# A change to a kernel

A Trainium2 kernel in Tile. Each change is traced through the code before it is run; then its result is given, and at the end why.

## The inputs

From the reference program:

~~~python
kernel_name = 'mk_decoder_postln_d2_seqx_r4_6b3a0f'
~~~

The reference program's inputs, by name, type and shape:

~~~text
x: float32 [16, 512, 256]
ctx_1024: float32 [16, 64, 256]
mask_1x1xSxS2_fk1: float32 [1, 1, 512, 64]
mask_BxS2_ik0: int32 [16, 64]
L0_attn_Wqkv: float32 [768, 256]
L0_attn_Wout: float32 [256, 256]
L0_attn_alpha: float32 [16, 8]
L0_attn_beta: float32 [16, 8]
L0_xattn_wq_w: float32 [256, 256]
L0_xattn_wq_b: float32 [256]
L0_xattn_wk_w: float32 [256, 256]
L0_xattn_wk_b: float32 [256]
L0_xattn_wv_w: float32 [256, 256]
L0_xattn_wv_b: float32 [256]
L0_xattn_wo_w: float32 [256, 256]
L0_xattn_wo_b: float32 [256]
L0_ffn_router_w: float32 [256, 8]
L0_ffn_router_b: float32 [8]
L0_ffn_routed_w1: float32 [8, 256, 128]
L0_ffn_routed_w3: float32 [8, 256, 128]
L0_ffn_routed_w2: float32 [8, 128, 256]
L0_ffn_shared_w1: float32 [2, 256, 128]
L0_ffn_shared_w3: float32 [2, 256, 128]
L0_ffn_shared_w2: float32 [2, 128, 256]
L1_attn_wq_lat: float32 [256, 64]
L1_attn_wk_lat: float32 [256, 64]
L1_attn_wv_lat: float32 [256, 64]
L1_attn_wq_heads: float32 [64, 256]
L1_attn_wk_heads: float32 [64, 256]
L1_attn_wv_heads: float32 [64, 256]
L1_attn_w_proj: float32 [256, 256]
L1_attn_b_proj: float32 [256]
L1_xattn_Wq: float32 [256, 256]
L1_xattn_bq: float32 [256]
L1_xattn_Wk: float32 [256, 256]
L1_xattn_bk: float32 [256]
L1_xattn_Wv: float32 [256, 256]
L1_xattn_bv: float32 [256]
L1_xattn_Wo: float32 [256, 256]
L1_xattn_bo: float32 [256]
L1_ffn_W1: float32 [256, 1024]
L1_ffn_b1: float32 [1024]
L1_ffn_quantum_phases: float32 [1024]
L1_ffn_quantum_weights_real: float32 [1024]
L1_ffn_quantum_weights_imag: float32 [1024]
L1_ffn_W2: float32 [1024, 256]
L1_ffn_b2: float32 [256]
~~~

## The kernel

This version passes the check below. Parts that the changes do not touch are left out, as marked.

~~~python
from contextlib import ExitStack
import numpy as np
import concourse.bass as bass
import concourse.tile as tile
from concourse import mybir
from concourse._compat import with_exitstack
from concourse.masks import make_identity
F32 = mybir.dt.float32
I32 = mybir.dt.int32
BF16 = mybir.dt.bfloat16
AF = mybir.ActivationFunctionType
ALU = mybir.AluOpType
AX = mybir.AxisListType
P = 128
D = 256
NC = D // P
S = 512
NT = S // P
H = 16
HD = 16
SK = 64
NG = 4
NE, NSH = 8, 2
DFF = 1024
NF = DFF // P
EPS = 1e-5
MASKED = -1e30
LOWEST = -3e38
ROUND = 12582912.0
TWO_PI = float(np.float32(6.283185))
INV_2PI = float(1.0 / (2.0 * np.pi))
PI_1 = 6.28125
PI_2 = 0.0019350051879882812
PI_3 = float(2.0 * np.pi - PI_1 - PI_2)
@with_exitstack
def decoder_kernel(ctx: ExitStack, tc: tile.TileContext, a: dict, out: bass.AP):
# ... lines 37 to 46 stand in the diff
    small = ctx.enter_context(tc.tile_pool(name="small", bufs=4))
    PS = bass.MemoryType.PSUM
# ... lines 49 to 60 stand in the diff
        return dpool.tile(shape, F32, tag="d4", name=name)
    queues = [nc.sync, nc.scalar]
    n_loads = [0]
    def load(dst, src):
        n_loads[0] += 1
        queues[n_loads[0] % 2].dma_start(dst, src)
    def load_x(b):
        x = xpool.tile([P, NT, D], F32, tag="x", name="x")
# ... lines 69 to 75 stand in the diff
        return c, mi
    def weight(name, cols):
        w = const.tile([P, NC, cols], F32, tag=name, name=name)
        load(w, a[name].rearrange("(c p) n -> p c n", p=P))
        return w
    def column(name, n):
        w = const.tile([P, n], F32, tag=name, name=name)
        with nc.allow_non_contiguous_dma(reason="a short vector, once"):
            load(w, a[name].rearrange("(c p) -> p c", p=P))
        return w
    def row(name, n):
        w = const.tile([P, n], F32, tag=name, name=name)
        load(w, a[name].partition_broadcast(P))
        return w
    nxt = load_x(0), *load_ctx(0)
    ident = const.tile([P, P], F32, tag="ident", name="ident")
    make_identity(nc, ident)
    wqk0 = weight("wqk0", 2 * NG * P)
    qfeat = const.tile([P, S], F32, tag="qfeat", name="qfeat")
    load(qfeat, a["qfeat"])
    kmat = const.tile([P, NG * P], F32, tag="kmat", name="kmat")
    load(kmat, a["kalpha"])
    for name, op in (("kbeta", ALU.add), ("kbeta_n", ALU.subtract)):
        part = d4([P, NG * P], name)
        load(part, a[name])
        nc.vector.tensor_tensor(kmat, kmat, part, op)
    wv0 = weight("wv0", D)
    wout0 = weight("wout0", D)
    cmask = const.tile([P, S], F32, tag="cmask", name="cmask")
    nc.gpsimd.memset(cmask, 0.0)
    nc.gpsimd.affine_select(
        out=cmask[:, S - P :], in_=cmask[:, S - P :], compare_op=ALU.is_ge,
        fill=MASKED, base=0, pattern=[[-1, P]], channel_multiplier=1,
    )
    vp = const.tile([P, NT, H, 2 * HD], F32, tag="vp", name="vp")
    nc.gpsimd.memset(vp, 1.0)
    parts = const.tile([P, NT, NG, 32], BF16, tag="parts", name="parts")
    whole = const.tile([P, NT, NG, 32], F32, tag="whole", name="whole")
    nc.gpsimd.memset(parts, 0.0)
    nc.gpsimd.memset(whole, 0.0)
    ident16 = const.tile([P, P], BF16, tag="ident16", name="ident16")
    nc.vector.tensor_copy(ident16, ident)
    ones16 = const.tile([P, P], BF16, tag="ones16", name="ones16")
    nc.gpsimd.memset(ones16, 1.0)
    onerow = const.tile([P, 1], F32, tag="onerow", name="onerow")
    load(onerow, a["onerow"])
    wq_x0 = weight("L0_xattn_wq_w", D)
    wk_x0 = weight("L0_xattn_wk_w", D)
    wv_x0 = weight("L0_xattn_wv_w", D)
    wo_x0 = weight("L0_xattn_wo_w", D)
    bq_x0 = column("L0_xattn_wq_b", NC)
    bk_x0 = column("L0_xattn_wk_b", NC)
    bv_x0 = row("L0_xattn_wv_b", D)
    bo_x0 = row("L0_xattn_wo_b", D)
    mask0 = const.tile([P, NT, SK], F32, tag="mask0", name="mask0")
    load(mask0, a["mask_1x1xSxS2_fk1"][0, 0].rearrange("(t p) k -> p t k", p=P))
    nc.vector.tensor_scalar(mask0, mask0, -1e9, None, ALU.mult)
    hmask = const.tile([P, H // NC], F32, tag="hmask", name="hmask")
# ... lines 134 to 139 left out
    w1 = const.tile([P, NX, NC, P], F32, tag="w1", name="w1")
    w3 = const.tile([P, NX, NC, P], F32, tag="w3", name="w3")
    w2 = const.tile([P, NX, D], F32, tag="w2", name="w2")
    for kind, lo, hi in (("shared", NE, NX), ("routed", 0, NE)):
        for e in range(lo, hi):
            for w, n in ((w1, "w1"), (w3, "w3")):
                load(w[:, e], a[f"L0_ffn_{kind}_{n}"][e - lo].rearrange("(c p) h -> p c h", p=P))
        load(w2[:, lo:hi], a[f"L0_ffn_{kind}_w2"].rearrange("e p d -> p e d"))
    prio = const.tile([P, NE], F32, tag="prio", name="prio")
    load(prio, a["prio"])
    wlat = const.tile([P, NC, 3, 64], F32, tag="wlat", name="wlat")
    for n, name in enumerate(("wq_lat", "wk_lat", "wv_lat")):
        load(wlat[:, :, n], a[f"L1_attn_{name}"].rearrange("(c p) n -> p c n", p=P))
    wqk1 = const.tile([P, NG * P], F32, tag="wqk1", name="wqk1")
    load(wqk1, a["wqk1"])
    wv1 = const.tile([64, D], F32, tag="wv1", name="wv1")
    load(wv1, a["L1_attn_wv_heads"])
    wproj = weight("L1_attn_w_proj", D)
    bproj = row("L1_attn_b_proj", D)
    wq_x1 = weight("L1_xattn_Wq", D)
    wk_x1 = weight("L1_xattn_Wk", D)
    wv_x1 = weight("L1_xattn_Wv", D)
    wo_x1 = weight("L1_xattn_Wo", D)
    bq_x1 = column("L1_xattn_bq", NC)
    bk_x1 = column("L1_xattn_bk", NC)
    bv_x1 = row("L1_xattn_bv", D)
    bo_x1 = row("L1_xattn_bo", D)
    ff1 = weight("L1_ffn_W1", DFF)
    ff2 = const.tile([P, NF, D], F32, tag="ff2", name="ff2")
    load(ff2, a["L1_ffn_W2"].rearrange("(f p) d -> p f d", p=P))
    b1 = column("L1_ffn_b1", NF)
    b2 = row("L1_ffn_b2", D)
    theta = column("L1_ffn_quantum_phases", NF)
    w_re = column("L1_ffn_quantum_weights_real", NF)
    w_im = column("L1_ffn_quantum_weights_imag", NF)
    minus_half = const.tile([P, NT], F32, tag="minus_half", name="minus_half")
    nc.gpsimd.memset(minus_half, -0.5)
    def rounded(dst, src):
        nc.vector.tensor_scalar(dst, src, ROUND, -ROUND, ALU.add, ALU.add)
    def vec(name):
        return const.tile([P, NF], F32, tag=name, name=name)
    turns, kk, sin_t, cos_t, coef, shift = map(vec, ("turns", "kk", "sin_t", "cos_t", "coef", "shift"))
    nc.vector.tensor_scalar(kk, theta, INV_2PI, None, ALU.mult)
    rounded(kk, kk)
    nc.vector.scalar_tensor_tensor(turns, kk, -PI_1, theta, ALU.mult, ALU.add)
    nc.vector.scalar_tensor_tensor(turns, kk, -PI_2, turns, ALU.mult, ALU.add)
    nc.vector.scalar_tensor_tensor(turns, kk, -PI_3, turns, ALU.mult, ALU.add)
    nc.vector.tensor_scalar(turns, turns, INV_2PI, None, ALU.mult)
    rounded(kk, turns)
    nc.vector.tensor_tensor(turns, turns, kk, ALU.subtract)
    nc.scalar.activation(sin_t, turns, AF.Sin, scale=TWO_PI)
    nc.vector.tensor_scalar(cos_t, turns, 0.25, None, ALU.add)
    rounded(kk, cos_t)
    nc.vector.tensor_tensor(cos_t, cos_t, kk, ALU.subtract)
    nc.scalar.activation(cos_t, cos_t, AF.Sin, scale=TWO_PI)
    nc.vector.tensor_tensor(cos_t, cos_t, w_re, ALU.mult)
    nc.vector.tensor_tensor(sin_t, sin_t, w_im, ALU.mult)
    nc.vector.tensor_tensor(coef, cos_t, sin_t, ALU.add)
# ... lines 198 to 217 stand in the diff
    def layernorm(x, t0, n):
        st = small.tile([P, n, 6], F32, tag=f"st{n}", name="st")
        mv = small.tile([P, n, 2], F32, tag=f"mv{n}", name="mv")
        rs = small.tile([P, n], F32, tag=f"rs{n}", name="rs")
        for t in range(n):
            nc.vector.bn_stats(st[:, t], x[:, t0 + t])
            nc.vector.bn_aggr(mv[:, t], st[:, t])
        nc.vector.tensor_scalar(rs, mv[:, :, 1], EPS, None, ALU.add)
        nc.gpsimd.tensor_tensor(rs, rs, minus_half[:, :n], ALU.pow)
        for t in range(n):
# ... lines 228 to 242 stand in the diff
        nc.vector.tensor_reduce(mx, t, AX.X, ALU.max)
        nc.vector.tensor_tensor(t, t, mx.unsqueeze(2).to_broadcast([P, n, SK]), ALU.subtract)
        nc.scalar.activation(t, t, AF.Exp)
        nc.vector.tensor_reduce(sm, t, AX.X, ALU.add)
        nc.vector.reciprocal(sm, sm)
        nc.gpsimd.tensor_tensor(t, t, sm.unsqueeze(2).to_broadcast([P, n, SK]), ALU.mult)
# ... lines 249 to 286 stand in the diff
                )
            if exact:
                nc.vector.tensor_tensor(q, p, q, ALU.add)
            else:
# ... lines 291 to 349 stand in the diff
            nc.vector.tensor_tensor(
                y[:, :, g * 64 : (g + 1) * 64].rearrange("p i (j d) -> p i j d", d=HD),
                p4[:, :, :, :HD],
# ... lines 353 to 436 stand in the diff
        q = d4([P, NC, S], "q")
        for m in range(NC):
# ... lines 439 to 448 stand in the diff
        p = pd()
        for m in range(NC):
            at = slice(m * SK, (m + 1) * SK)
            mm_chunks(p[:, at], lambda c: wk_x0[:, c, m * P : (m + 1) * P], lambda c: cT[:, c])
            nc.vector.scalar_tensor_tensor(
                kbd[:, m],
                p[:, at].unsqueeze(1).to_broadcast([P, H // NC, SK]),
                bk_x0[:, m : m + 1],
                hmask.unsqueeze(2).to_broadcast([P, H // NC, SK]),
# ... lines 458 to 464 stand in the diff
            mm_chunks(p[half * SK : (half + 1) * SK, :D], lambda c: cT[:, c], lambda c: wv_x0[:, c])
        nc.vector.tensor_tensor(vbd, p[:, :D], bv_x0, ALU.add)
        vbd3 = vbd.rearrange("p (n d) -> p n d", d=2 * HD)
# ... lines 468 to 480 stand in the diff
                    e[:, m * 8 : (m + 1) * 8],
                    p.rearrange("p (h k) -> p h k", k=SK),
                    HD**-0.5,
                    mask0[:, t].unsqueeze(1).to_broadcast([P, 8, SK]),
# ... lines 485 to 492 stand in the diff
            o = pd()
            for hb in range(2):
# ... lines 495 to 528 stand in the diff
        def wide(v):
            return v.unsqueeze(2).to_broadcast([P, NT, NE])
        logits = vec("logits")
        p = pd()
        for t in range(NT):
            mm_chunks(p[:, t * NE : (t + 1) * NE], lambda c: xT[:, c, t * P : (t + 1) * P], lambda c: router_w[:, c])
        nc.vector.tensor_tensor(
            logits,
            p[:, : NT * NE].rearrange("p (t e) -> p t e", e=NE),
# ... lines 538 to 544 stand in the diff
            nc.vector.tensor_reduce(top, logits, AX.X, ALU.max)
            nc.vector.tensor_tensor(pick, logits, wide(top), ALU.is_equal)
            nc.vector.tensor_tensor(pick, pick, prio.unsqueeze(1).to_broadcast([P, NT, NE]), ALU.mult)
            nc.vector.tensor_reduce(at, pick, AX.X, ALU.max)
            nc.vector.tensor_tensor(pick, pick, wide(at), ALU.is_equal)
            if n == 0:
                nc.vector.scalar_tensor_tensor(logits, pick, LOWEST, logits, ALU.mult, ALU.add)
            tops.append(top)
            picks.append(pick)
        second, first = vec("second", 1), vec("first", 1)
        nc.vector.tensor_tensor(second, tops[1], tops[0], ALU.subtract)
        nc.scalar.activation(second, second, AF.Exp)
        nc.vector.tensor_scalar(first, second, 1.0, None, ALU.add)
        nc.vector.reciprocal(first, first)
        nc.vector.tensor_tensor(second, second, first, ALU.mult)
        gates = picks[0]
        nc.vector.tensor_tensor(gates, gates, wide(first), ALU.mult)
        nc.vector.tensor_tensor(picks[1], picks[1], wide(second), ALU.mult)
        nc.vector.tensor_tensor(gates, gates, picks[1], ALU.add)
        def hidden(e):
            gate = pd()
            mm_chunks(gate, lambda c: w1[:, e, c], lambda c: xT[:, c])
# ... lines 567 to 603 stand in the diff
        nc.vector.tensor_scalar(keep, mi, 0.0, None, ALU.not_equal)
        nc.vector.tensor_scalar(neg, keep, 10000.0, -10000.0, ALU.mult, ALU.add)
        kT = cpool.tile([P, NC, SK], F32, tag="kT", name="kT")
        p = pd()
        for m in range(NC):
# ... lines 609 to 666 stand in the diff
                mm_chunks(p, lambda c: ff1[:, c, f * P : (f + 1) * P], lambda c: xT[:, c])
                if f % 2 == 0:
                    pair = d4([P, 2, S], "act")
                acts[f] = pair[:, f % 2]
                nc.scalar.activation(acts[f], p, AF.Identity, bias=b1[:, f : f + 1])
                v = u[:, f - f0]
                k = ppool.tile([P, S], F32, tag="h", name="k", bufs=3)
                nc.gpsimd.tensor_scalar(
                    v, acts[f], 0.1 * INV_2PI, turns[:, f : f + 1], ALU.mult, ALU.add
# ... lines 676 to 689 stand in the diff
        state[b] = x, c, mi
        if b + 1 < B:
            state["in", b + 1] = load_x(b + 1), *load_ctx(b + 1)
        yield from attention0(x)
    def layer0_d(b):
# ... lines 695 to 701 stand in the diff
        yield from attention1(state[b][0])
    def layer1_d(b):
# ... lines 704 to 726 stand in the diff
    for b in range(1, B):
        mixed(a1(b - 1), d0(b))
        mixed(a0(b + 1) if b + 1 < B else a1(b), d1(b - 1))
    if B == 1:
        mixed(a1(0))
    mixed(d1(B - 1))
def _laid_out(i):
    z = np.zeros
    a = {k: np.asarray(v) for k, v in i.items() if not k.startswith("L0_attn_")}
    for k in ("L1_attn_wq_heads", "L1_attn_wk_heads"):
        del a[k]
    wqkv = np.asarray(i["L0_attn_Wqkv"]).T
    qk = z((D, 2, H, 32), np.float32)
    qk[:, :, :, :HD] = wqkv[:, : 2 * D].reshape(D, 2, H, HD)
    a["wqk0"] = qk.reshape(D, -1)
    a["wv0"] = wqkv[:, 2 * D :]
    a["wout0"] = np.asarray(i["L0_attn_Wout"]).T
    heads = z((2, 64, H, 32), np.float32)
    heads[0, :, :, :HD] = np.asarray(i["L1_attn_wq_heads"]).reshape(64, H, HD)
    heads[1, :, :, :HD] = np.asarray(i["L1_attn_wk_heads"]).reshape(64, H, HD)
    a["wqk1"] = heads.reshape(P, -1)
    R = HD // 2
    omega = 10000.0 ** (-2.0 * np.arange(R) / HD)
    angle = omega[:, None] * np.arange(S)[None, :]
    trig = z((4, 32, S), np.float32)
    trig[:, 16:24], trig[:, 24:32] = np.cos(angle), np.sin(angle)
    a["qfeat"] = trig.reshape(P, S)
    alpha, beta = np.asarray(i["L0_attn_alpha"]), np.asarray(i["L0_attn_beta"])
    ka, kb, kn = (z((P, H, 32), np.float32) for _ in range(3))
    for r in range(R):
        cos, sin = 16 + r, 24 + r
        ka[cos, :, cos] = ka[sin, :, sin] = alpha[:, r]
        kb[cos, :, sin] = kn[sin, :, cos] = beta[:, r]
    a["kalpha"], a["kbeta"], a["kbeta_n"] = (k.reshape(P, -1) for k in (ka, kb, kn))
    p = np.arange(P)
    a["hmask"] = (p[:, None] // HD == np.arange(H // NC)[None, :]).astype(np.float32)
    a["vmask"] = (p[:, None] // SK == np.arange(2 * HD)[None, :] // HD).astype(np.float32)
    a["onerow"] = (p % 32 == HD).astype(np.float32)[:, None]
    a["prio"] = np.tile(np.arange(NE, 0, -1, dtype=np.float32), (P, 1))
    return {k: np.ascontiguousarray(v) for k, v in a.items()}
def kernel(**inputs):
    import concourse.bacc as bacc
    from concourse.bass_utils import run_bass_kernel_spmd
    nc = bacc.Bacc("TRN2", target_bir_lowering=False, num_devices=1)
    arrays, aps = {}, {}
    for name, v in _laid_out(inputs).items():
        arrays[f"in_{name}"] = v
        aps[name] = nc.dram_tensor(f"in_{name}", v.shape, mybir.dt.from_np(v.dtype), kind="ExternalInput").ap()
    shape = tuple(inputs["x"].shape)
    out = nc.dram_tensor("out_x", shape, F32, kind="ExternalOutput").ap()
# ... lines 777 to 780 left out
~~~

## The check

Each version is built for the chip and then run in the instruction-level simulator with its race detector on. The run must end, and the outputs must be finite and agree with the reference within bounds. A version can fail by a data race, a semaphore race, a deadlock, NaN or inf, wrong values, a read of memory that it has not written, or a refusal by the build. The simulator fills memory that was never written with NaN and refuses most reads of bytes that still belong to an earlier tile. Tile gives a tile its slot at its first write; tiles of one tag take their slots in the order in which the code first writes them, while other ready work may be reordered; a deadlock over slots is found when the kernel is built. The race detector takes semaphore waits and drains, with what follows from them, as order. Queue order serves between TensorE's matmuls and transposes, except in the row-tile case below; on another engine it does not order a compute instruction's write after an earlier compute instruction's read, whatever the distance. It also counts as data races, when nothing orders them, two engines on one PSUM bank and 32-partition quadrant, reads included; two matmuls from different row tiles of one tiling mode into one bank and quadrant; and two Pool instructions in which different Q7 cores both read or both write the same 16 partitions, the cores being counted from each operand's start partition. A wait on an engine's compute instruction covers its earlier compute instructions. Most reads of SBUF or PSUM bytes last written under another tensor's name are refused, padding included.

## Change 1, to the kernel above

~~~diff
--- before.py
+++ after.py
@@ -37,10 +37,10 @@
     nc = tc.nc
     B = a["x"].shape[0]
     const = ctx.enter_context(tc.tile_pool(name="const", bufs=1))
-    xpool = ctx.enter_context(tc.tile_pool(name="xpool", bufs=4))
+    xpool = ctx.enter_context(tc.tile_pool(name="xpool", bufs=3))
     apool = ctx.enter_context(tc.tile_pool(name="apool", bufs=2))
     qkpool = ctx.enter_context(tc.tile_pool(name="qkpool", bufs=3))
-    ppool = ctx.enter_context(tc.tile_pool(name="ppool", bufs=5))
+    ppool = ctx.enter_context(tc.tile_pool(name="ppool", bufs=8))
     dpool = ctx.enter_context(tc.tile_pool(name="dpool", bufs=6))
     upool = ctx.enter_context(tc.tile_pool(name="upool", bufs=1))
     cpool = ctx.enter_context(tc.tile_pool(name="cpool", bufs=1))
@@ -49,12 +49,12 @@
     ps_a = ctx.enter_context(tc.tile_pool(name="ps_a", bufs=4, space=PS))
     ps_o = ctx.enter_context(tc.tile_pool(name="ps_o", bufs=1, space=PS))
     ps_d = ctx.enter_context(tc.tile_pool(name="ps_d", bufs=3, space=PS))
-    def pa(dtype=F32):
-        return ps_a.tile([P, 512], dtype, tag="pa", name="pa")
+    def pa():
+        return ps_a.tile([P, 512], F32, tag="pa", name="pa")
     def po():
         return ps_o.tile([P, 512], F32, tag="po", name="po")
-    def pd():
-        return ps_d.tile([P, 512], F32, tag="pd", name="pd")
+    def pd(dtype=F32):
+        return ps_d.tile([P, 512], dtype, tag="pd", name="pd")
     def a4(shape, name):
         return apool.tile(shape, F32, tag="a4", name=name)
     def d4(shape, name):
@@ -69,7 +69,7 @@
         nc.sync.dma_start(x, a["x"][b].rearrange("(t p) d -> p t d", p=P))
         return x
     def load_ctx(b):
-        c = cpool.tile([SK, D], F32, tag="ctx", name="ctx", bufs=2)
+        c = cpool.tile([SK, D], F32, tag="ctx", name="ctx", bufs=1)
         nc.sync.dma_start(c, a["ctx_1024"][b])
         mi = cpool.tile([P, SK], I32, tag="mi", name="mi", bufs=4)
         nc.sync.dma_start(mi, a["mask_BxS2_ik0"][b].partition_broadcast(P))
@@ -198,20 +198,24 @@
     nc.vector.tensor_tensor(coef, coef, w_im, ALU.mult)
     nc.vector.tensor_scalar(coef, coef, 0.1, None, ALU.mult)
     nc.vector.scalar_tensor_tensor(shift, b1, 0.1 * INV_2PI, turns, ALU.mult, ALU.add)
+    def mm(*args, **kw):
+        tc.keep_in_program_order(nc.tensor.matmul(*args, **kw))
+    def mt(*args):
+        tc.keep_in_program_order(nc.tensor.transpose(*args))
     def mm_chunks(dst, lhs, rhs, n=NC):
         for c in range(n):
-            nc.tensor.matmul(dst, lhs(c), rhs(c), start=(c == 0), stop=(c == n - 1))
-    def features(x, new, psum):
+            mm(dst, lhs(c), rhs(c), start=(c == 0), stop=(c == n - 1))
+    def features(x, new):
         xT = new([P, NC, S], "xT")
         for c in range(NC):
-            p = psum()
+            p = pd()
             for t in range(NT):
-                nc.tensor.transpose(p[:, t * P : (t + 1) * P], x[:, t, c * P : (c + 1) * P], ident)
+                mt(p[:, t * P : (t + 1) * P], x[:, t, c * P : (c + 1) * P], ident)
             if c == 0:
                 nc.scalar.copy(xT[:, c], p)
             else:
                 nc.vector.tensor_copy(xT[:, c], p)
-            yield 0.5
+            yield 0.45, 1.2 * c
         return xT
     def add_bias(x, bias):
         nc.gpsimd.tensor_tensor(x, x, bias.unsqueeze(1).to_broadcast([P, NT, D]), ALU.add)
@@ -228,15 +232,15 @@
             nc.vector.tensor_scalar(
                 x[:, t0 + t], x[:, t0 + t], mv[:, t, 0:1], rs[:, t : t + 1], ALU.subtract, ALU.mult
             )
-    def project_norm(x, lhs, w, psum, n=NC):
+    def project_norm(x, lhs, w):
         for t0 in range(0, NT, 2):
-            p = psum().rearrange("p (t d) -> p t d", t=2)
+            p = pd().rearrange("p (t d) -> p t d", t=2)
             for t in range(2):
                 cols = slice((t0 + t) * P, (t0 + t + 1) * P)
-                mm_chunks(p[:, t], lambda c: lhs[c][:, cols], lambda c: w[:, c], n)
-                yield 0.43 * n
+                mm_chunks(p[:, t], lambda c: lhs[:, c, cols], lambda c: w[:, c])
             nc.vector.tensor_tensor(x[:, t0 : t0 + 2], p, x[:, t0 : t0 + 2], ALU.add)
             layernorm(x, t0, 2)
+            yield 1.7, 6.0 if t0 else 0.0
     def softmax(t, n, name):
         mx = small.tile([P, n], F32, tag=f"mx{n}", name=f"mx_{name}")
         sm = small.tile([P, n], F32, tag=f"sm{n}", name=f"sm_{name}")
@@ -249,38 +253,37 @@
     def causal_attention(queries_keys, exact):
         y = a4([P, NT, D], "y")
         groups = {}
-        def maxima(g, i):
-            if i == 0:
-                q, k = yield from queries_keys(g)
-                m = small.tile([P, NT, NG, 1], F32, tag="m", name="m")
-                groups[g] = dict(q=q, k=k, m=m)
+        wide_banks = [[(3, 0)], [(2, 0), (0, 384)], [(1, 0)]]
+        def maxima(g, w, pair):
             q, k, m = (groups[g][n] for n in "qkm")
-            kw = (i + 1) * P
-            banks = [pa() for _ in range(4)]
-            for j in range(4):
-                rows = slice(32 * j, 32 * j + 32)
-                nc.tensor.matmul(
-                    banks[j][:, :kw], q[rows, i * P : (i + 1) * P], k[rows, :kw], start=True, stop=True
-                )
-            for j in range(4):
-                junk = ppool.tile([P, S], BF16, tag="junk", name="junk", bufs=2)
-                nc.vector.tensor_tensor_reduce(
-                    out=junk[:, :kw], in0=banks[j][:, :kw], in1=cmask[:, S - kw :],
-                    scale=-1.0, scalar=-LOWEST, op0=ALU.add, op1=ALU.min, accum_out=m[:, i, j],
-                )
-            if i == NT - 1 and exact:
+            banks = [pa() for _ in range(2)]
+            for i, at in wide_banks[w]:
+                kw = (i + 1) * P
+                for j, p in zip(pair, banks):
+                    rows = slice(32 * j, 32 * j + 32)
+                    mm(p[:, at : at + kw], q[rows, i * P : (i + 1) * P], k[rows, :kw], start=True, stop=True)
+            for i, at in wide_banks[w]:
+                kw = (i + 1) * P
+                for j, p in zip(pair, banks):
+                    junk = ppool.tile([P, S], BF16, tag="junk", name="junk", bufs=1)
+                    nc.vector.tensor_tensor_reduce(
+                        out=junk[:, :kw], in0=p[:, at : at + kw], in1=cmask[:, S - kw :],
+                        scale=-1.0, scalar=-LOWEST, op0=ALU.add, op1=ALU.min, accum_out=m[:, i, j],
+                    )
+        def spread(g):
+            m = groups[g]["m"]
+            if exact:
                 nc.gpsimd.tensor_copy(whole[:, :, :, HD : HD + 1], m)
-            elif i == NT - 1:
-                for n in range(3):
-                    nc.gpsimd.tensor_copy(parts[:, :, :, n : n + 1], m)
-                    if n < 2:
-                        nc.gpsimd.tensor_tensor(m, m, parts[:, :, :, n : n + 1], ALU.subtract)
-            yield 0.25 * (i + 1)
+                return
+            for n in range(3):
+                nc.gpsimd.tensor_copy(parts[:, :, :, n : n + 1], m)
+                if n < 2:
+                    nc.gpsimd.tensor_tensor(m, m, parts[:, :, :, n : n + 1], ALU.subtract)
         def rows_of_maxima(g):
             q, wide = groups[g]["q"], whole if exact else parts
-            p = pa(F32 if exact else BF16)
+            p = pd(F32 if exact else BF16)
             for i in range(NT):
-                nc.tensor.transpose(
+                mt(
                     p[:, i * P : (i + 1) * P],
                     wide[:, i].rearrange("p j r -> p (j r)"),
                     ident if exact else ident16,
@@ -291,59 +294,63 @@
                 mrow = qkpool.tile([P, S], BF16, tag="mrow", name="mrow", bufs=2)
                 nc.scalar.copy(mrow, p)
                 groups[g]["mrow"] = mrow
-            yield 0.4
-        def exponentials(g, kb):
+        def exponentials(g, w, pair):
             q, k = groups[g]["q"], groups[g]["k"]
-            cols = slice(kb * P, S)
-            n = S - kb * P
-            banks = [pa() for _ in range(4)]
-            for j in range(4):
-                rows = slice(32 * j, 32 * j + 32)
-                nc.tensor.matmul(
-                    banks[j][:, :n], k[rows, kb * P : (kb + 1) * P], q[rows, cols],
-                    start=True, stop=exact,
-                )
+            banks = [pa() for _ in range(2)]
+            parts_of = [(NT - 1 - b, at) for b, at in wide_banks[w]]
+            for kb, at in parts_of:
+                n = S - kb * P
+                for j, p in zip(pair, banks):
+                    rows = slice(32 * j, 32 * j + 32)
+                    mm(
+                        p[:, at : at + n], k[rows, kb * P : (kb + 1) * P], q[rows, kb * P :],
+                        start=True, stop=exact,
+                    )
+            def less_maxima():
+                for kb, at in parts_of:
+                    n = S - kb * P
+                    for j, p in zip(pair, banks):
+                        rows = slice(32 * j, 32 * j + 3)
+                        mm(
+                            p[:, at : at + n], ones16[rows], groups[g]["mrow"][rows, kb * P :],
+                            start=False, stop=True,
+                        )
+            def finish():
+                width = sum(S - kb * P for kb, _ in parts_of)
+                for j, p in zip(pair, banks):
+                    e = ppool.tile([P, S], F32, tag="e", name="e")
+                    nc.scalar.activation(e[:, :width], p[:, :width], AF.Exp)
+                    for _, at in parts_of:
+                        nc.gpsimd.affine_select(
+                            out=e[:, at : at + P], in_=e[:, at : at + P], compare_op=ALU.is_ge,
+                            fill=0.0, base=0, pattern=[[1, P]], channel_multiplier=-1,
+                        )
+                    groups[g]["e", w, j] = e
             if not exact:
-                mrow = groups[g]["mrow"]
-                for j in range(4):
-                    rows = slice(32 * j, 32 * j + 3)
-                    nc.tensor.matmul(
-                        banks[j][:, :n], ones16[rows], mrow[rows, cols], start=False, stop=True
-                    )
-            es = []
-            for p in banks:
-                e = ppool.tile([P, S], F32, tag="e", name="e")
-                nc.scalar.activation(e[:, :n], p[:, :n], AF.Exp)
-                nc.gpsimd.affine_select(
-                    out=e[:, :P], in_=e[:, :P], compare_op=ALU.is_ge,
-                    fill=0.0, base=0, pattern=[[1, P]], channel_multiplier=-1,
-                )
-                es.append(e)
-            groups[g]["es", kb] = es
-            yield 0.3 * (NT - kb)
-        def values(g, kb):
-            if kb == 0:
+                less_maxima()
+            finish()
+        def values(g, w):
+            if w == 0:
                 groups[g]["o"] = po()
             o = groups[g]["o"]
-            cols = slice(kb * P, S)
-            n = S - kb * P
-            es = groups[g].pop(("es", kb))
-            for j in range(4):
-                nc.tensor.matmul(
-                    o[32 * j : 32 * j + 32, cols], vp[:, kb, 4 * g + j], es[j][:, :n],
-                    start=(kb == 0), stop=(kb == NT - 1),
-                )
-            yield 0.22 * (NT - kb)
-            if kb < NT - 1:
-                return
-            os = ppool.tile([P, S], F32, tag="os", name="os", bufs=1)
-            nc.scalar.copy(os, o)
-            groups[g]["os"] = os
+            es = [groups[g].pop(("e", w, j)) for j in range(4)]
+            for b, at in wide_banks[w]:
+                kb = NT - 1 - b
+                n = S - kb * P
+                for j in range(4):
+                    mm(
+                        o[32 * j : 32 * j + 32, kb * P :], vp[:, kb, 4 * g + j], es[j][:, at : at + n],
+                        start=(kb == 0), stop=(w == 2),
+                    )
+            if w == 2:
+                os = ppool.tile([P, S], F32, tag="os", name="os", bufs=1)
+                nc.scalar.copy(os, o)
+                groups[g]["os"] = os
         def divided(g):
             os = groups[g]["os"]
-            p = pa()
+            p = pd()
             for i in range(NT):
-                nc.tensor.transpose(p[:, i * P : (i + 1) * P], os[:, i * P : (i + 1) * P], ident)
+                mt(p[:, i * P : (i + 1) * P], os[:, i * P : (i + 1) * P], ident)
             p4 = p.rearrange("p (i j d) -> p i j d", j=NG, d=2 * HD)
             r = small.tile([P, NT, NG, 1], F32, tag="r", name="r")
             nc.vector.reciprocal(r, p4[:, :, :, HD : HD + 1])
@@ -353,84 +360,126 @@
                 r.to_broadcast([P, NT, NG, HD]),
                 ALU.mult,
             )
-            yield 0.45
-        steps, lead, lag = NG * NT, NT + 2, 1
-        for n in range(steps + lead + lag + 1):
-            if n < steps:
-                yield from maxima(*divmod(n, NT))
-            if n >= NT and n % NT == 0 and n <= steps:
-                yield from rows_of_maxima(n // NT - 1)
-            if 0 <= n - lead < steps:
-                yield from exponentials(*divmod(n - lead, NT))
-            v = n - lead - lag
-            if 0 <= v < steps:
-                yield from values(*divmod(v, NT))
-            if v >= NT and v % NT == 0:
-                yield from divided(v // NT - 1)
-        return (yield from features(y, a4, pa))
+        pairs = ((0, 1), (2, 3))
+        m_units = [(g, w, h) for g in range(NG) for w in range(3) for h in (0, 1)]
+        e_units = [(g, w, h) for g in range(NG) for w in range(3) for h in (1, 0)]
+        paces = (1.1, 1.25, 0.65)
+        n_m = n_e = 0
+        rows_at, values_at, divided_at = {}, {}, {}
+        round_ = 0
+        last = None
+        while last is None or round_ <= last:
+            units = []
+            can_m, can_e = n_m < len(m_units), False
+            if n_e < len(e_units):
+                g = e_units[n_e][0]
+                can_e = g in rows_at and round_ > rows_at[g]
+            if can_m and can_e:
+                units = [("m", m_units[n_m]), ("e", e_units[n_e])]
+            elif can_m:
+                units = [("m", u) for u in m_units[n_m : n_m + 2]]
+            elif can_e:
+                units = [("e", u) for u in e_units[n_e : n_e + 2]]
+            while len(groups) < NG and (n_m + 4) // 6 >= len(groups):
+                q, k = yield from queries_keys(len(groups))
+                m = small.tile([P, NT, NG, 1], F32, tag="m", name="m")
+                groups[len(groups)] = dict(q=q, k=k, m=m)
+            for g in [g for g, r in rows_at.items() if r == round_]:
+                rows_of_maxima(g)
+                yield 0.45, 0.0
+            pace = 0.0
+            for kind, (g, w, h) in units:
+                pace = max(pace, paces[w])
+                if kind == "m":
+                    maxima(g, w, pairs[h])
+                    n_m += 1
+                    if (w, h) == (2, 1):
+                        spread(g)
+                        rows_at[g] = round_ + 2
+                else:
+                    exponentials(g, w, pairs[h])
+                    n_e += 1
+                    if h == 0:
+                        values_at[round_ + 2] = g, w
+            if units:
+                yield pace, 0.0
+            if round_ in values_at:
+                g, w = values_at[round_]
+                values(g, w)
+                yield paces[w] * 0.85, 0.0
+                if w == 2:
+                    divided_at[round_ + 1] = g
+            if round_ in divided_at:
+                g = divided_at[round_]
+                divided(g)
+                yield 0.5, 2.0 if g == NG - 1 else 0.0
+                if g == NG - 1:
+                    last = round_
+            round_ += 1
+        return (yield from features(y, a4))
     def fill_values(t, p):
         nc.scalar.copy(vp[:, t, :, :HD], p.rearrange("p (h d) -> p h d", d=HD))
     def attention0(x):
-        xT = yield from features(x, a4, pa)
+        xT = yield from features(x, a4)
         for t in range(NT):
-            p = pa()
+            p = pd()
             mm_chunks(p[:, :D], lambda c: xT[:, c, t * P : (t + 1) * P], lambda c: wv0[:, c])
             fill_values(t, p[:, :D])
-            yield 0.86
+            yield 0.86, 0.0
         def queries_keys(g):
             q = qkpool.tile([P, S], F32, tag="q", name="q")
             k = qkpool.tile([P, S], F32, tag="k", name="k")
-            p = pa()
+            p = pd()
             mm_chunks(p, lambda c: wqk0[:, c, g * P : (g + 1) * P], lambda c: xT[:, c])
             nc.vector.scalar_tensor_tensor(q, p, HD**-0.5, qfeat, ALU.mult, ALU.add)
-            yield 1.7
-            p = pa()
+            yield 1.7, 0.0
+            p = pd()
             for c in range(NC):
-                nc.tensor.matmul(
+                mm(
                     p, wqk0[:, c, (NG + g) * P : (NG + g + 1) * P], xT[:, c], start=(c == 0), stop=False
                 )
-            nc.tensor.matmul(p, kmat[:, g * P : (g + 1) * P], qfeat, start=False, stop=True)
+            mm(p, kmat[:, g * P : (g + 1) * P], qfeat, start=False, stop=True)
             nc.scalar.copy(k, p)
-            yield 2.6
+            yield 2.6, 0.0
             return q, k
         yT = yield from causal_attention(queries_keys, False)
-        yield from project_norm(x, [yT[:, c] for c in range(NC)], wout0, pa)
+        yield from project_norm(x, yT, wout0)
     def attention1(x):
-        xT = yield from features(x, a4, pa)
+        xT = yield from features(x, a4)
         add_bias(x, bproj)
         lat = a4([P, 2, S], "lat")
-        p = pa()
+        p = pd()
         mm_chunks(p, lambda c: wlat[:, c, 0:2].rearrange("p n d -> p (n d)"), lambda c: xT[:, c])
         nc.scalar.copy(lat[:, 0], p)
-        yield 1.7
-        p = pa()
+        yield 1.7, 0.0
+        p = pd()
         mm_chunks(p[:64], lambda c: wlat[:, c, 2], lambda c: xT[:, c])
         nc.vector.tensor_copy(lat[:64, 1], p[:64])
-        yield 1.7
+        yield 1.7, 0.0
         for t in range(NT):
-            p = pa()
-            nc.tensor.matmul(p[:, :D], lat[:64, 1, t * P : (t + 1) * P], wv1, start=True, stop=True)
+            p = pd()
+            mm(p[:, :D], lat[:64, 1, t * P : (t + 1) * P], wv1, start=True, stop=True)
             fill_values(t, p[:, :D])
-            yield 0.43
+            yield 0.43, 0.0
         def queries_keys(g):
             q = qkpool.tile([P, S], F32, tag="q", name="q")
             k = qkpool.tile([P, S], F32, tag="k", name="k")
-            p = pa()
-            nc.tensor.matmul(p, wqk1[0:64, g * P : (g + 1) * P], lat[0:64, 0], start=True, stop=True)
+            p = pd()
+            mm(p, wqk1[0:64, g * P : (g + 1) * P], lat[0:64, 0], start=True, stop=True)
             nc.scalar.mul(q, p, HD**-0.5)
-            yield 0.86
-            p = pa()
-            nc.tensor.matmul(p, wqk1[64:128, g * P : (g + 1) * P], lat[64:128, 0], start=True, stop=True)
+            yield 0.86, 0.0
+            p = pd()
+            mm(p, wqk1[64:128, g * P : (g + 1) * P], lat[64:128, 0], start=True, stop=True)
             nc.scalar.activation(k, p, AF.Identity, bias=onerow)
-            yield 0.86
+            yield 0.86, 0.0
             return q, k
         yT = yield from causal_attention(queries_keys, True)
-        yield from project_norm(x, [yT[:, c] for c in range(NC)], wproj, pa)
+        yield from project_norm(x, yT, wproj)
     def context(c):
         cT = cpool.tile([P, NC, SK], F32, tag="cT", name="cT", bufs=3)
         p = pd()
         for n in range(NC):
-            nc.tensor.transpose(p[:, n * SK : (n + 1) * SK], c[:, n * P : (n + 1) * P], ident[:SK, :SK])
+            mt(p[:, n * SK : (n + 1) * SK], c[:, n * P : (n + 1) * P], ident[:SK, :SK])
         nc.vector.tensor_copy(cT.rearrange("p c k -> p (c k)"), p[:, : NC * SK])
         return cT
     def queries(xT, w, bias):
@@ -439,10 +488,10 @@
             p = pd()
             mm_chunks(p, lambda c: w[:, c, m * P : (m + 1) * P], lambda c: xT[:, c])
             nc.scalar.activation(q[:, m], p, AF.Identity, bias=bias[:, m : m + 1])
-            yield 1.7
+            yield 1.7, 0.0
         return q
     def cross0(x, cT):
-        xT = yield from features(x, d4, pd)
+        xT = yield from features(x, d4)
         add_bias(x, bo_x0)
         q = yield from queries(xT, wq_x0, bq_x0)
         kbd = d4([P, NC, H // NC, SK], "kbd")
@@ -458,7 +507,7 @@
                 ALU.add,
                 ALU.mult,
             )
-        yield 0.8
+        yield 0.8, 0.0
         vbd = cpool.tile([P, D], F32, tag="vbd", name="vbd", bufs=2)
         p = pd()
         for half in range(2):
@@ -468,13 +517,13 @@
         nc.vector.tensor_tensor(
             vbd3, vbd3, vmask.unsqueeze(1).to_broadcast([P, H // 2, 2 * HD]), ALU.mult
         )
-        yield 1.7
+        yield 1.7, 0.0
         yT = d4([P, NC, S], "yT")
         def probs(t):
             e = d4([P, H, SK], "e")
             for m in range(NC):
                 p = pd()
-                nc.tensor.matmul(
+                mm(
                     p, q[:, m, t * P : (t + 1) * P], kbd[:, m].rearrange("p h k -> p (h k)"), start=True, stop=True
                 )
                 nc.vector.scalar_tensor_tensor(
@@ -485,8 +534,9 @@
                     ALU.mult,
                     ALU.add,
                 )
-                yield 0.86
-            softmax(e, H, "x0")
+                if m == NC - 1:
+                    softmax(e, H, "x0")
+                yield 0.86, 0.0
             return e
         def values(t, e):
             e2 = e.rearrange("p h k -> p (h k)")
@@ -495,34 +545,38 @@
                 p, eT = pd(), ppool.tile([P, S], F32, tag="h", name="eT", bufs=3)
                 for n in range(4):
                     at = (hb * 4 + n) * P
-                    nc.tensor.transpose(p[:, n * P : (n + 1) * P], e2[:, at : at + P], ident)
+                    mt(p[:, n * P : (n + 1) * P], e2[:, at : at + P], ident)
                 if hb == 0:
                     nc.scalar.copy(eT, p)
                 else:
                     nc.vector.tensor_copy(eT, p)
-                yield 0.45
+                yield 0.45, 0.9
                 for n in range(4):
-                    nc.tensor.matmul(
+                    mm(
                         o[32 * n : 32 * n + 32, hb * P : (hb + 1) * P],
                         vbd3[:, hb * 4 + n],
                         eT[:, n * P : (n + 1) * P],
                         start=True,
                         stop=True,
                     )
-                yield 0.25
+                if hb == 0:
+                    yield 0.25, 0.0
             nc.scalar.copy(
                 yT[:, :, t * P : (t + 1) * P], o[:, : NC * P].rearrange("p (c q) -> p c q", c=NC)
             )
-        pending = None
+            yield 0.25, 1.0 if t == NT - 1 else 0.0
+        pending = []
         for t in range(NT):
             e = yield from probs(t)
-            if pending is not None:
-                yield from values(*pending)
-            pending = (t, e)
-        yield from values(*pending)
-        yield from project_norm(x, [yT[:, c] for c in range(NC)], wo_x0, pd)
+            pending.append((t, e))
+            if len(pending) > 2:
+                yield from values(*pending.pop(0))
+        for n, (t, e) in enumerate(pending):
+            yield 0.0, 3.0 * n
+            yield from values(t, e)
+        yield from project_norm(x, yT, wo_x0)
     def experts(x):
-        xT = yield from features(x, d4, pd)
+        xT = yield from features(x, d4)
         def vec(name, n=NE):
             shape = [P, NT, n] if n > 1 else [P, NT]
             return small.tile(shape, F32, tag=f"r_{name}", name=f"r_{name}", bufs=2)
@@ -538,7 +592,7 @@
             router_b.unsqueeze(1).to_broadcast([P, NT, NE]),
             ALU.add,
         )
-        yield 2.0
+        yield 2.0, 0.0
         tops, picks = [], []
         for n in range(2):
             top, pick, at = vec(f"top{n}", 1), vec(f"pick{n}"), vec(f"at{n}", 1)
@@ -567,37 +621,39 @@
             h = ppool.tile([P, S], F32, tag="h", name="h", bufs=3)
             nc.scalar.activation(h, gate, AF.Tanh, scale=0.5)
             nc.vector.scalar_tensor_tensor(h, h, 1.0, gate, ALU.add, ALU.mult)
-            yield 1.7
+            yield 1.7, 0.0
             up = pd()
             mm_chunks(up, lambda c: w3[:, e, c], lambda c: xT[:, c])
             nc.vector.scalar_tensor_tensor(h, h, 0.5, up, ALU.mult, ALU.mult)
-            yield 1.7
+            yield 1.7, 0.0
             return h
         def down(e, h):
             for t0 in range(0, NT, 2):
                 p = pd().rearrange("p (t d) -> p t d", t=2)
                 for t in range(2):
-                    nc.tensor.matmul(
+                    mm(
                         p[:, t], h[:, (t0 + t) * P : (t0 + t + 1) * P], w2[:, e], start=True, stop=True
                     )
-                yield 0.86
                 if e >= NE:
                     nc.vector.tensor_tensor(x[:, t0 : t0 + 2], p, x[:, t0 : t0 + 2], ALU.add)
-                    continue
-                for t in range(2):
-                    nc.vector.scalar_tensor_tensor(
-                        x[:, t0 + t], p[:, t], gates[:, t0 + t, e : e + 1], x[:, t0 + t], ALU.mult, ALU.add
-                    )
+                else:
+                    for t in range(2):
+                        nc.vector.scalar_tensor_tensor(
+                            x[:, t0 + t], p[:, t], gates[:, t0 + t, e : e + 1], x[:, t0 + t], ALU.mult, ALU.add
+                        )
+                yield 0.86, 0.0
         pending = None
         for e in [*range(NE, NX), *range(NE)]:
             h = yield from hidden(e)
             if pending is not None:
                 yield from down(*pending)
             pending = (e, h)
+        yield 0.0, 2.0
         yield from down(*pending)
         layernorm(x, 0, NT)
+        yield 0.0, 8.0
     def cross1(x, cT, mi):
-        xT = yield from features(x, d4, pd)
+        xT = yield from features(x, d4)
         add_bias(x, bo_x1)
         keep = cpool.tile([P, SK], F32, tag="keep", name="keep")
         neg = cpool.tile([P, SK], F32, tag="neg", name="neg")
@@ -609,58 +665,58 @@
             at = slice(m * SK, (m + 1) * SK)
             mm_chunks(p[:, at], lambda c: wk_x1[:, c, m * P : (m + 1) * P], lambda c: cT[:, c])
             nc.vector.tensor_scalar(kT[:, m], p[:, at], bk_x1[:, m : m + 1], None, ALU.add)
-        yield 0.8
+        yield 0.8, 0.0
         q = yield from queries(xT, wq_x1, bq_x1)
         v = cpool.tile([P, D], F32, tag="vbd", name="v", bufs=2)
         p = pd()
         for half in range(2):
             mm_chunks(p[half * SK : (half + 1) * SK, :D], lambda c: kT[:, c], lambda c: wv_x1[:, c])
         nc.vector.tensor_tensor(v, p[:, :D], bv_x1, ALU.add)
-        yield 1.7
+        yield 1.7, 0.0
         p = pd()
         for t in range(NT):
             mm_chunks(p[:, t * SK : (t + 1) * SK], lambda c: q[:, c, t * P : (t + 1) * P], lambda c: kT[:, c])
-        yield 1.7
         e = d4([P, NT, SK], "e")
         def wide(v):
             return v.unsqueeze(1).to_broadcast([P, NT, SK])
         nc.vector.tensor_tensor(e, p[:, : NT * SK].rearrange("p (t k) -> p t k", k=SK), wide(keep), ALU.mult)
         nc.vector.tensor_tensor(e, e, wide(neg), ALU.add)
         softmax(e, NT, "x1")
+        yield 1.8, 5.5
         e2 = e.rearrange("p t k -> p (t k)")
         p = pd()
         for n in range(2):
-            nc.tensor.transpose(p[:, n * P : (n + 1) * P], e2[:, n * P : (n + 1) * P], ident)
+            mt(p[:, n * P : (n + 1) * P], e2[:, n * P : (n + 1) * P], ident)
         eT = ppool.tile([P, S], F32, tag="h", name="eT", bufs=3)
         nc.scalar.copy(eT[:, : 2 * P], p[:, : 2 * P])
-        yield 0.3
+        yield 0.3, 1.0
         yT = d4([P, NC, S], "yT")
         for m in range(NC):
             for half in range(2):
                 p = pd()
                 rows = slice(half * SK, (half + 1) * SK)
                 for n in range(2):
-                    nc.tensor.matmul(
+                    mm(
                         p[:, n * P : (n + 1) * P],
                         v[rows, m * P : (m + 1) * P],
                         eT[rows, n * P : (n + 1) * P],
                         start=True,
                         stop=True,
                     )
-                yield 0.45
                 dst = yT[:, m].rearrange("p (n h q) -> p n h q", n=2, h=2)[:, :, half]
                 src = p[:, : 2 * P].rearrange("p (n q) -> p n q", n=2)
                 if half == 0:
                     nc.scalar.copy(dst, src)
                 else:
                     nc.vector.tensor_copy(dst, src)
-        yield from project_norm(x, [yT[:, c] for c in range(NC)], wo_x1, pd)
+                yield 0.45, 1.0 if (m, half) == (NC - 1, 1) else 0.0
+        yield from project_norm(x, yT, wo_x1)
     def feed_forward(x):
-        xT = yield from features(x, d4, pd)
+        xT = yield from features(x, d4)
         add_bias(x, b2)
         acts = [None] * NF
         half = NF // 2
-        for f0 in range(0, NF, half):
+        def up(f0):
             u = upool.tile([P, half, S], F32, tag="u", name="u")
             for f in range(f0, f0 + half):
                 p = pd()
@@ -676,14 +732,35 @@
                 )
                 rounded(k, v)
                 nc.gpsimd.tensor_tensor(v, v, k, ALU.subtract)
-                yield 1.7
-            flat = u.rearrange("p f s -> p (f s)")
-            nc.scalar.activation(flat, flat, AF.Sin, scale=TWO_PI)
-            for f in range(f0, f0 + half):
-                v = u[:, f - f0]
-                nc.vector.scalar_tensor_tensor(acts[f], v, coef[:, f : f + 1], acts[f], ALU.mult, ALU.add)
-                nc.scalar.activation(acts[f], acts[f], AF.Relu)
-        yield from project_norm(x, acts, ff2, pd, NF)
+                if f == f0 + half - 1:
+                    flat = u.rearrange("p f s -> p (f s)")
+                    nc.scalar.activation(flat, flat, AF.Sin, scale=TWO_PI)
+                    for g in range(f0, f0 + half):
+                        w = u[:, g - f0]
+                        nc.vector.scalar_tensor_tensor(acts[g], w, coef[:, g : g + 1], acts[g], ALU.mult, ALU.add)
+                        nc.scalar.activation(acts[g], acts[g], AF.Relu)
+                yield 1.7, 0.0
+        banks = []
+        def down(f0):
+            for t in range(NT):
+                if t % 2 == 0 and f0 == 0:
+                    banks.append(pd().rearrange("p (t d) -> p t d", t=2))
+                p = banks[t // 2]
+                for f in range(f0, f0 + half):
+                    mm(
+                        p[:, t % 2], acts[f][:, t * P : (t + 1) * P], ff2[:, f],
+                        start=(f == 0), stop=(f == NF - 1),
+                    )
+                if t % 2 and f0:
+                    pair = slice(t - 1, t + 1)
+                    nc.vector.tensor_tensor(x[:, pair], p, x[:, pair], ALU.add)
+                    layernorm(x, t - 1, 2)
+                yield 1.7, 0.0
+        yield from up(0)
+        yield from up(half)
+        yield from down(0)
+        yield 0.0, 6.0
+        yield from down(half)
     state = {}
     def layer0_a(b):
         x, c, mi = state.pop(("in", b))
@@ -695,7 +772,7 @@
         x, c, mi = state[b]
         cT = context(c)
         state[b] = x, cT, mi
-        yield 0.2
+        yield 0.2, 0.0
         yield from cross0(x, cT)
         yield from experts(x)
     def layer1_a(b):
@@ -704,23 +781,34 @@
         x, cT, mi = state.pop(b)
         yield from cross1(x, cT, mi)
         yield from feed_forward(x)
+        yield 0.0, 0.0
         nc.sync.dma_start(out[b].rearrange("(t p) d -> p t d", p=P), x)
+    clock = [0.0]
+    ready = {}
     def mixed(*stages):
-        live = [[0.0, n, g, total] for n, (g, total) in enumerate(stages)]
+        live = [[0.0, n, g, total, b] for n, (b, g, total) in enumerate(stages)]
         while live:
-            s = min(live)
+            free = [s for s in live if ready.get(s[4], 0.0) <= clock[0]]
+            if not free:
+                clock[0] = min(ready[s[4]] for s in live)
+                continue
+            s = min(free)
             try:
-                s[0] += next(s[2]) / s[3]
+                cost, wait = next(s[2])
             except StopIteration:
                 live.remove(s)
+                continue
+            s[0] += cost / s[3]
+            clock[0] += cost
+            ready[s[4]] = clock[0] + wait
     def a0(b):
-        return layer0_a(b), 66.0
+        return b, layer0_a(b), 74.0
     def d0(b):
-        return layer0_d(b), 78.0
+        return b, layer0_d(b), 80.0
     def a1(b):
-        return layer1_a(b), 58.0
+        return b, layer1_a(b), 60.0
     def d1(b):
-        return layer1_d(b), 42.0
+        return b, layer1_d(b), 45.0
     state["in", 0] = nxt
     mixed(a0(0))
     mixed(*([a0(1)] if B > 1 else []), d0(0))
~~~

### Trace

1. Hunks in order:
   - xpool goes 4→3, ppool 5→8, ctx 2→1.
   - The dtype argument moves from `pa` to `pd`.
   - `mm`/`mt` wrap TensorE calls with `keep_in_program_order`.
   - `features`, `project_norm` and projections move to `pd` (3 banks).
   - `maxima`/`exponentials` work on head pairs with `wide_banks`, two parts sharing a `pa` bank.
   - `values` runs per packed unit, and a round scheduler replaces the step loop.
   - cross0 holds two pending tiles.
   - `feed_forward` is split into `up`/`down`, with `banks` held across both halves.
   - `mixed` gets a clock and waits.

2. Space. The e tag holds `[P, 512]` F32, 2048 B a slot. Three more slots add 6144 B, since h, os and junk state their own bufs. One x slot is 4·256·4 = 4096 B less, one junk slot 1024 B less, and ctx 256·4 = 1024 B less. The net change is 0 bytes, so SBUF does not grow. PSUM is 4+1+3 = 8 banks as before, and a BF16 `pd` tile still takes one bank.

3. Does ctx with one slot deadlock? `load_ctx(1)` is written in `layer0_a(0)`, while ctx 0 is read only by `context(c)` in `layer0_d(0)`. The load therefore waits for transposes later in the text. Those need ctx 0 and a `pd` bank, not x(2) or the later loads. x(1) is loaded ahead of ctx(1). Tile assigns the slot at first write and may move other ready work, so no cycle closes here. The same holds for x(3), which waits for x(0)'s store.

4. e slots, by rounds. n_m is 2, 4, 6, 8, 10 after rounds 0–4. `rows_at[0] = 4`, and exponentials start in round 5, with n_e = 1, 2, 3, 4 after rounds 5–8. Two e tiles per unit make 8 live at the end of round 8's units. `values_at[8]` then runs `values(0, 0)` and frees four. Rounds 9 and 10 fill to 8 again, and `values_at[10]` frees four. Eight slots suffice. Last trip: group 3's w=2 values set `divided_at`, which sets `last`.

5. q/k slots (3). Group 3 is built when `(n_m + 4) // 6 >= 3`, so at n_m = 14, the start of round 9. q0 is read until n_e = 6 in round 10. The two projections of group 3 thus sit in `pd` banks until TensorE passes round 10. Could TensorE then stop for a third and fourth `pd` bank?
   - Own stream: between there and round 10 only `pa` and `po` are taken.
   - Other stream: it has one bank left. By the costs, round 9 falls near 29 of 74 for a0 and 23 of 60 for a1, about 0.39 to 0.47. There d0 is in `experts`, past cross0's o-plus-p pair, and d1 is in `up`.
   - Each of those takes one bank, freed by ScalarE or VectorE. `down`, holding two banks, comes near 0.64 and later, after group 3's q and k.

   No cycle is found, though the waits shift these figures a little.

6. Row tiles. In `maxima`, rows `32*j` for the two heads of a pair go to different banks. Both parts of one bank come from the same j, and `less_maxima` uses rows `32*j : 32*j+3`, the same row tile. No two row tiles meet in one bank. The column tiles in `values` write separate quadrants.

7. Written bits in `exponentials`, with exact False (layer 0). For w=1, `wide_banks[1]` is `[(2, 0), (0, 384)]`, so `parts_of` = [(kb 1, at 0), (kb 3, at 384)].
   - First matmul: `p[:, 0:384]`, `start=True, stop=exact`. It clears the bank's bits and sets columns 0–383.
   - Second matmul: `p[:, 384:512]`, `start=True` again, same `p`, all 128 partitions.

   The Trainium skill's PSUM page states that a first_mm matmul clears the bits of the whole 2 KiB bank over the quadrants it writes, not only its own columns. So columns 0–383 now have clear bits, with scores intact as data. `less_maxima` then writes `p[:, 0:384]` with `start=False`. The bits are clear, so it overwrites: the scores of kb=1 are lost and the bank holds only the negated row maximum. Part kb=3 at 384 is still set and accumulates correctly.

8. Does anything restore it? Program order in `exponentials` puts both `start=True` matmuls ahead of `less_maxima()` for each j, and `mm` asks for that order. `stop` has no effect on the bits. Nothing rewrites the scores. `finish` takes `AF.Exp` of the bank, so for keys 128–255 and queries 128–511 every head gets exp(-max) instead of exp(score - max). The affine_select only zeroes the masked corner. The numerator and the ones column of vp both use these weights, so division does not cancel the error. The values are finite for ordinary score sizes: the maxima are of moderate size, and the denominator keeps positive terms.

9. For exact True (layer 1) each part is one matmul with `start=True` and no later accumulate. Data outside the written columns are kept when bits clear, so that path is right. In `maxima` too every part is single, hence right.

10. `values`: kb=0 starts over all 512 columns per quadrant, then kb 1, 3, 2 accumulate with `start=False` on set bits. This is correct.

11. `feed_forward.down`. NF = 8, half = 4. In `down(0)` t=0 writes `p[:, 0]` with start at f=0 and accumulates f 0–3. Then t=1 writes `p[:, 1]` of the same bank with start at f=0, which clears t=0's bits. In `down(half)` t=0, f=4 has start False on clear bits and overwrites, so the sums of f 0–3 are lost for t=0, and likewise t=2. t=1 and t=3 keep their bits. This is a second, independent loss of partial sums, just before the output.

12. `project_norm` and `mm_chunks` finish each group before the next starts in the bank, so the clear costs nothing there. cross0's moved softmax and pending list keep reads after writes.

13. Weighing. The deadlock question over `pd` in step 5 depends on interleaving and was not found to close. The bit clears in steps 7 and 11 occur on every schedule and, on a chip, raise no error by the PSUM page and leave finite numbers. Half the feed-forward sum is missing for two of four row blocks, and layer 0's attention weights are wrong. The forecast is a comparison failure with finite wrong values.

Verdict before the run: it gives wrong values (chance of passing: 4 in 100).

### Result

The version deadlocked.

~~~text
DeadlockException: Deadlock detected!
Tile keep_6194 (needed by I-6196, InstTensorScalarPtr from kernel.py::660) is waiting for a slot of tag 'keep' (without tag= or offset=, a tile's tag is its name) of pool 'cpool' (bufs=1); all of that tag's slots are held by keep_3786.
Tile x_3749 (needed by I-3750, InstDMACopy from kernel.py::69) is waiting for a slot of tag 'x' (without tag= or offset=, a tile's tag is its name) of pool 'xpool' (bufs=3); all of that tag's slots are held by x_1121, x_258, x_91.
Tile mi_8569 (needed by I-8570, InstDMACopy from kernel.py::75) is waiting for a slot of tag 'mi' (without tag= or offset=, a tile's tag is its name) of pool 'cpool' (bufs=4); all of that tag's slots are held by mi_1125, mi_262, mi_3753, mi_6161.
Tile ctx_3751 (needed by I-3752, InstDMACopy from kernel.py::73) is waiting for a slot of tag 'ctx' (without tag= or offset=, a tile's tag is its name) of pool 'cpool' (bufs=1); all of that tag's slots are held by ctx_1123.
Tile q_2934 (needed by I-2938, InstActivation from kernel.py::469) is waiting for a slot of tag 'q' (without tag= or offset=, a tile's tag is its name) of pool 'qkpool' (bufs=3); all of that tag's slots are held by q_2579, q_2634, q_2751.
Tile k_2935 (needed by I-2941, InstActivation from kernel.py::473) is waiting for a slot of tag 'k' (without tag= or offset=, a tile's tag is its name) of pool 'qkpool' (bufs=3); all of that tag's slots are held by k_2580, k_2635, k_2752.
Tile pd_2946 (needed by I-2948, InstMatmult from kernel.py::204) is waiting for a slot of tag 'pd' (without tag= or offset=, a tile's tag is its name) of pool 'ps_d' (bufs=3); all of that tag's slots are held by pd_2926, pd_2936, pd_2939.
If the tiles on a line above must be live at the same time, raise bufs= for their tag or give some of them another tag.
  line 865, in kernel: with tile.TileContext(nc) as tc:
~~~

## Trying a fix

The message shows attention1 beside cross0. pd_2936 and pd_2939 hold group 3's projections; their copies need q_2934 and k_2935, while three earlier groups hold all q and k slots. The third bank, pd_2926, fits `o` of cross0's `values`, and pd_2946 its next transpose bank. Group 3 is built at n_m = 14, round 9, but group 0's q and k are read until n_e = 6, round 10. `mm` and `mt` keep TensorE in text order, so the transpose blocks those last reads: a cycle. Step 5 weighed this but placed the other stream past cross0. The `while` condition set it off. A repair must emit group 0's last reads first; a fourth q and k slot would cost 4096 B. The clears in steps 7 and 11 are mended too.

~~~diff
--- before.py
+++ after.py
@@ -307,7 +307,5 @@
                         start=True, stop=exact,
                     )
-            def less_maxima():
-                for kb, at in parts_of:
-                    n = S - kb * P
+                if not exact:
                     for j, p in zip(pair, banks):
                         rows = slice(32 * j, 32 * j + 3)
@@ -327,6 +325,4 @@
                         )
                     groups[g]["e", w, j] = e
-            if not exact:
-                less_maxima()
             finish()
         def values(g, w):
@@ -381,5 +377,5 @@
             elif can_e:
                 units = [("e", u) for u in e_units[n_e : n_e + 2]]
-            while len(groups) < NG and (n_m + 4) // 6 >= len(groups):
+            while len(groups) < NG and (n_m + 4) // 6 >= len(groups) and n_e >= 6 * (len(groups) - 2):
                 q, k = yield from queries_keys(len(groups))
                 m = small.tile([P, NT, NG, 1], F32, tag="m", name="m")
@@ -741,19 +737,18 @@
                         nc.scalar.activation(acts[g], acts[g], AF.Relu)
                 yield 1.7, 0.0
-        banks = []
         def down(f0):
             for t in range(NT):
-                if t % 2 == 0 and f0 == 0:
-                    banks.append(pd().rearrange("p (t d) -> p t d", t=2))
-                p = banks[t // 2]
+                if t % 2 == 0:
+                    p = pd().rearrange("p (t d) -> p t d", t=2)
                 for f in range(f0, f0 + half):
                     mm(
                         p[:, t % 2], acts[f][:, t * P : (t + 1) * P], ff2[:, f],
-                        start=(f == 0), stop=(f == NF - 1),
+                        start=(f == f0), stop=(f == f0 + half - 1),
                     )
-                if t % 2 and f0:
+                if t % 2:
                     pair = slice(t - 1, t + 1)
                     nc.vector.tensor_tensor(x[:, pair], p, x[:, pair], ALU.add)
-                    layernorm(x, t - 1, 2)
+                    if f0:
+                        layernorm(x, t - 1, 2)
                 yield 1.7, 0.0
         yield from up(0)
~~~

Group 3 is now built at the start of round 11, when n_e is 6, and its first maxima unit comes in round 13, so its copies wait only for earlier TensorE work. Each attention part finishes its sum before the next start in its bank, and each half of `down` is a complete sum added to x. No slots are added. The risks are another slot cycle in the mixed streams, a fault in left-out lines, and a slightly different rounding of x. Chance of passing: 77 in 100.

The patched version passed the check.

The build and all values pass in the simulator; the patched version was not run on a chip. For the check the patch cures the slot cycle. It gives up group 3's lead, from round 9 to round 11, and the feed-forward sums held in PSUM across both halves: each half is now added to `x`. The regrouped starts, in `exponentials` and in `down`, were not tested alone, so neither is proven necessary. The sentence that a repair "must emit group 0's last reads first" is too strict: another slot for q and k, if room were made in SBUF for its 4096 B, would also let those copies run, but no such version was run.

## Why change 1 failed

A slot must not be awaited by work that blocks its last reader. The rule comes from the message, the account of slots under "The check" and the order that `mm` and `mt` request. The old kernel left TensorE unpinned, took projections from `pa`, apart from cross0's `pd` banks, and built group 3 at step 12, after `exponentials` of group 0 ended at step 9.

On a chip. The build stops while the instructions are being ordered, so no program exists and nothing reaches a chip.

The trace in hindsight. Step 5 went wrong. It had the fatal facts but closed on "There d0 is in `experts`, past cross0's o-plus-p pair", from ratios of cost to total, and its remark that the waits shift these figures "a little" did not hold. `mixed` skips a stage while `ready` exceeds `clock[0]`, and cross0's `yield 0.45, 0.9` hands the other stage turns whatever the ratios. The ids fit both projections of group 3 falling between the `hb = 0` transposes and their matmuls. Following the clock, or refusing to rest on interleaving, would have shown it.

Step 13 put a numerical fault first, although a slot cycle ends the build before any number exists. Steps 7 and 11 argue a second fault from the PSUM page. No run showed it alone, and the patched version no longer has the orders that they describe.

To carry over. When a change pins TensorE to program order and evacuates results into slots whose present tiles have their last reader later in that order, count the PSUM banks that stay stuck and those that the other stream holds across a yield. Do not rest on estimated costs to say where the other stream stands.
